# A change to a kernel

A Trainium2 kernel in raw Bass. Each change is traced through the code before it is run; then its result is given, and at the end why.

## The inputs

From the reference program:

~~~python
kernel_name = 'mk_sandwich_d1_jaxref_r4_bc5a52'
~~~

The reference program's inputs, by name, type and shape:

~~~text
L0_attn_x: float32 [8, 512, 512]
L0_attn_Wq: float32 [512, 512]
L0_attn_bq: float32 [512]
L0_attn_Wk: float32 [128, 512]
L0_attn_bk: float32 [128]
L0_attn_Wv: float32 [128, 512]
L0_attn_bv: float32 [128]
L0_attn_Wo: float32 [512, 512]
L0_attn_bo: float32 [512]
L0_ffn_wa: float32 [512, 16]
L0_ffn_rg: float32 [16, 512, 256]
L0_ffn_rgb: float32 [16, 256]
L0_ffn_rw1: float32 [16, 512, 256]
L0_ffn_rb1: float32 [16, 256]
L0_ffn_rw2: float32 [16, 256, 512]
L0_ffn_rb2: float32 [16, 512]
L0_ffn_sg: float32 [2, 512, 256]
L0_ffn_sgb: float32 [2, 256]
L0_ffn_sw1: float32 [2, 512, 256]
L0_ffn_sb1: float32 [2, 256]
L0_ffn_sw2: float32 [2, 256, 512]
L0_ffn_sb2: float32 [2, 512]
~~~

## The kernel

This version passes the check below. Parts that the changes do not touch are left out, as marked.

~~~python
import numpy as np
import concourse.bass as bass
from concourse import mybir
from contextlib import ExitStack
from itertools import islice
F32 = mybir.dt.float32
F32R = mybir.dt.float32r
BF16 = mybir.dt.bfloat16
I32 = mybir.dt.int32
ALU = mybir.AluOpType
ACT = mybir.ActivationFunctionType
AX = mybir.AxisListType
B, T, D = 8, 512, 512
NQ, NKV, HD, GROUP = 16, 4, 32, 4
E, F, SH = 16, 256, 2
NT = B * T // 128
NS = 2 * NT + E - 1
NSLOT = 7
XW = 516
EPS = 1e-5
SCALE = float(HD) ** -0.5
class Engine:
    def __init__(self, sem):
        self.sem, self.count, self.seen, self.todo = sem, 0, {}, []
    def __call__(self, fn, *waits, signal=True):
        self.wait(*waits)
        if not signal:
            self.todo.append(fn)
            return None
        self.count += 1
        self.todo.append(lambda e, s=self.sem: fn(e).then_inc(s, 1))
        return (self.sem, self.count)
    def wait(self, *waits):
        for sem, value in waits:
            if self.seen.get(id(sem), 0) < value:
                self.seen[id(sem)] = value
                self.todo.append(lambda e, s=sem, v=value: e.wait_ge(s, v))
    def dma(self, stream, fn, *waits):
        self.wait(*waits)
        self.todo.append(lambda e, s=stream.sem: fn(e).then_inc(s, 16))
        stream.count += 16
        return (stream.sem, stream.count)
    def run(self, e):
        for fn in self.todo:
            fn(e)
class Stream:
    def __init__(self, sem):
        self.sem, self.count = sem, 0
    def all(self):
        return (self.sem, self.count)
class Slots:
    def __init__(self, n):
        self.n, self.at, self.free, self.busy = n, -1, [[] for _ in range(n)], [False] * n
    def take(self):
        self.at += 1
        while self.busy[self.at % self.n]:
            assert not all(self.busy)
            self.at += 1
        i = self.at % self.n
        self.busy[i] = True
        return i
    def done(self, i, tokens):
        self.free[i], self.busy[i] = tokens, False
def interleave(*threads):
    live = [[g, w, 0.0] for g, w in threads]
    while live:
        for t in list(live):
            t[2] += t[1]
            while t[2] >= 1.0:
                t[2] -= 1.0
                try:
                    next(t[0])
                except StopIteration:
                    live.remove(t)
                    break
def program(nc, x, wq, bq, wk, bk, wv, bv, wo, bo, wa, w1, b1, w2, b2, rb, trig, trigk, sel, out):
    XT = nc.dram_tensor("xt_scratch", [NT, 128, 1024], F32, kind="Internal").ap()
    XN = nc.dram_tensor("xn_scratch", [NT, 128, D], F32, kind="Internal").ap()
    X1 = nc.dram_tensor("x1_scratch", [NT, 128, D], F32, kind="Internal").ap()
    XS = nc.dram_tensor("xs_scratch", [NS * 128, XW], F32, kind="Internal").ap()
    YS = nc.dram_tensor("ys_scratch", [NS * 128, D], F32, kind="Internal").ap()
    x_t = x.rearrange("b (i p) d -> (b i) p d", p=128)
    out_t = out.rearrange("b (i p) d -> (b i) p d", p=128)
    ctx = ExitStack()
    with ctx:
        def sem(name):
            return ctx.enter_context(nc.semaphore(name))
        pe, act, dve, pool, sp = (Engine(sem(n)) for n in ("s_pe", "s_act", "s_dve", "s_pool", "s_sp"))
        bank = [ctx.enter_context(nc.psum_tensor(f"bank{i}", [128, 512], F32)) for i in range(8)]
        oh = ctx.enter_context(nc.sbuf_tensor("oh", [128, 2, NT, E], BF16))
        pw = ctx.enter_context(nc.sbuf_tensor("pw", [128, 2, NT], F32))
        iw = ctx.enter_context(nc.sbuf_tensor("iw", [128, 4, E], F32))
        ident = ctx.enter_context(nc.sbuf_tensor("ident", [128, 128], F32))
        ones = ctx.enter_context(nc.sbuf_tensor("ones", [2, 128], F32R))
        mhalf = ctx.enter_context(nc.sbuf_tensor("mhalf", [128, 4], F32))
        def here():
            return -(-nc.sbuf_base // 32) * 32
        t_i0 = pool(lambda e: e.memset(ident[:, :], 0.0))
        t_id = pool(lambda e: e.affine_select(out=ident[:, :], in_=ident[:, :], compare_op=ALU.not_equal,
                                              fill=1.0, base=0, pattern=[[-1, 128]], channel_multiplier=1), t_i0)
        t_mh = pool(lambda e: e.memset(mhalf[:, :], -0.5))
        t_iw = pool(lambda e: e.iota(iw[:, :, :], pattern=[[0, 4], [-1, E]], base=E, channel_multiplier=0,
                                     allow_small_or_imprecise_dtypes=True))
        def split(src, hi, lo, w, hi_free=()):
            th = act(lambda e: e.activation(hi, src, ACT.Copy), *w, *hi_free)
            tl = dve(lambda e: e.tensor_tensor(lo, src, hi, ALU.subtract), th)
            return th, tl
        actx = ExitStack()
        with actx:
            def sb(name, shape, dt=F32):
                return actx.enter_context(nc.sbuf_tensor(name, shape, dt))
# ... lines 112 to 126 left out
            NP = 5
            P = sb("P", [128, NP, 512])
# ... lines 129 to 134 left out
            bv_s = sb("bv_s", [2, 128], F32R)
            bst = sb("bst", [128, 4, 6])
            mv = sb("mv", [128, 4, 2])
            ve = sb("ve", [128, 4])
            rs = sb("rs", [128, 4])
            high = here()
            wo_s = sb("wo_s", [128, 2, 4, 512], F32R)
# ... lines 142 to 144 left out
            yT = sb("yT", [128, 2, 4, 512])
            den = sb("den", [16, 2, 512])
            rc = sb("rc", [48, 512], F32R)
            ynr = sb("ynr", [128, 2, 512], F32R)
            af = sb("af", [128, 4, E])
            kk = sb("kk", [128, 4, E])
            rr = sb("rr", [128, 4, 1])
            pp = sb("pp", [128, 2, 4, 1])
            zero = sb("zero", [128, XW // 4])
            last4 = sb("last4", [128, 4], I32)
            bst2 = sb("bst2", [128, 6])
            mv2 = sb("mv2", [128, 2])
            ve2 = sb("ve2", [128, 1])
            rs2 = sb("rs2", [128, 1])
            xr = sb("xr", [128, 512])
            x1 = sb("x1", [128, 512])
            xn = yn = sb("xn", [128, 512])
            xt2 = ynr
            d_x = Stream(sem("d_x"))
            x_first = sp.dma(d_x, lambda e: e.dma_start(xin[:, :, :], x[0].rearrange("(i p) d -> p i d", p=128)))
            ld = [Stream(sem(f"ld{i}")) for i in range(8)]
            flat = yT[:, :, :, :].rearrange("p a b c -> p a (b c)")
            pf = P[:, :, :].rearrange("p a b -> p (a b)")
            for dst, src in ((bq_s[:, :], bq), (bk_s[:, :], bk), (cs[:, :, :], trig), (ck[:, :, :], trigk)):
                t_c = sp.dma(ld[0], lambda e, d=dst, s=src: e.dma_start(d, s))
            def load_split(n, a, dst, src):
                tl = sp.dma(ld[n], lambda e: e.dma_start(a, src))
                th = act(lambda e: e.activation(dst(0), a, ACT.Copy), tl)
                return dve(lambda e: e.tensor_tensor(dst(1), a, dst(0), ALU.subtract), th)
            load_split(1, pf[:, 0:512], lambda h: wv_s[:, h, :, :].rearrange("p a b -> p (a b)"), wv)
            load_split(2, pf[:, 512:1024], lambda h: wk_s[:, h, :, :].rearrange("p a b -> p (a b)"), wk)
# ... lines 176 to 178 left out
            for m, (dst, src, n) in enumerate(((bv_s, bv, 128), (bo_s, bo, 512))):
# ... lines 180 to 183 left out
                th = act(lambda e, a=a, r=row: e.activation(r, a, ACT.Copy), tl, *w)
                t1 = dve(lambda e, a=a, r=row, q=q: e.tensor_tensor(q, a, r, ALU.subtract), th)
                t2 = act(lambda e, d=dst, q=q: e.activation(d[0:2, :], q, ACT.Copy), t1)
                t3 = act(lambda e, d=dst, r=row: e.activation(d[0:1, :], r[0:1, :], ACT.Copy), t2)
            tl = sp.dma(ld[7], lambda e: e.dma_start(xn[0:48, :], sel))
            t_w = act(lambda e: e.activation(sel_s[:, :, :].rearrange("p a b -> p (a b)"), xn[0:48, :], ACT.Copy), tl)
            t_rc0 = dve(lambda e: e.memset(rc[:, :].bitcast(F32), 0.0), t_w, (dve.sem, dve.count))
            t_ones = dve(lambda e: e.memset(ones[:, :].bitcast(F32), 1.0))
            t_v1 = dve(lambda e: e.memset(Vs[:, :, :, :, 32:33], 1.0))
            t_km = dve(lambda e: e.memset(Ks[96:97, :, :, :].bitcast(F32), -1.0))
            t_m0 = pool(lambda e: e.memset(msk[:, :], 0.0))
            t_msk = pool(lambda e: e.affine_select(out=msk[:, 384:512], in_=msk[:, 384:512], compare_op=ALU.is_ge,
                                                   fill=-1e30, base=0, pattern=[[-1, 128]], channel_multiplier=1), t_m0)
            t_zero = pool(lambda e: e.memset(zero[:, :], 0.0))
            t_l4 = pool(lambda e: e.iota(last4[:, :], pattern=[[0, 4]], base=2 * NT * 128, channel_multiplier=1))
            setup = [t_c, t_w, t_rc0, t_ones, t_v1, t_km, t_id, t_mh]
            m_bank = bank[2:5]
            G = Slots(2)
            M = Slots(3)
            U = Slots(2)
            Y = Slots(1)
            PS = Slots(NP)
            YR = Slots(2)
            d_q = [Stream(sem(f"d_q{i}")) for i in range(2)]
            d_k = [Stream(sem(f"d_k{i}")) for i in range(2)]
            d_m = [Stream(sem(f"d_m{i}")) for i in range(2)]
            d_y = [Stream(sem(f"d_y{i}")) for i in range(2)]
            d_xr = Stream(sem("d_xr"))
            d_st = [Stream(sem(f"d_st{i}")) for i in range(B)]
            xin_free = []
            xT_free, st_free, rp_free = [], [], []
# ... lines 215 to 219 left out
            xT_ok = {}
            def products(ps, n, lhs, rhs, waits, first=True, last_=True):
                tok = None
                for k in range(n):
                    for j, (a, b_) in enumerate(((0, 0), (0, 1), (1, 0))):
                        s, e_ = first and k == 0 and j == 0, last_ and k == n - 1 and j == 2
                        tok = pe(lambda e, l=lhs(a, k), r=rhs(b_, k), s=s, z=e_: e.matmul(ps, l, r, start=s, stop=z),
                                 *waits, signal=e_)
                        waits = ()
                return tok
            def prep(b):
                t_l = x_first if b == 0 else sp.dma(
                    d_x, lambda e: e.dma_start(xin[:, :, :], x[b].rearrange("(i p) d -> p i d", p=128)), *xin_free)
                yield
# ... lines 234 to 282 left out
            def rope_a(pa, ra, ba, tab, n, t_p):
                o = slice(0, n)
                for j in range(2):
                    t = dve(lambda e, j=j: e.scalar_tensor_tensor(rp[o, j, :], pa[ra, :], ba, tab[ra, j, :], ALU.add, ALU.mult),
                            t_p, *rp_free)
                return t
            def rope_b(pb, rb_, bb, tab, n, t_p):
                o = slice(0, n)
                t = None
                for j in range(2):
                    w = [t] if t else []
                    t1 = dve(lambda e, j=j: e.scalar_tensor_tensor(tmp[o, :], pb[rb_, :], bb, tab[rb_, 1 - j, :],
                                                                 ALU.add, ALU.mult), t_p, *w)
                    t = dve(lambda e, j=j: e.tensor_tensor(rp[o, j, :], rp[o, j, :], tmp[o, :],
                                                           ALU.add if j else ALU.subtract), t1)
                return t1, t
# ... lines 299 to 344 left out
                def reduce(m, parts, t_p):
                    for h, i, at in parts:
                        n = 128 * (i + 1)
                        o = 4 * (h % 4) + i
                        t_m = dve(lambda e, at=at, o=o, n=n: e.tensor_tensor_reduce(
                            out=m_bank[m][:, at:at + n], in0=m_bank[m][:, at:at + n], in1=msk[:, 512 - n:512], scale=1.0,
                            scalar=-3e38, op0=ALU.add, op1=ALU.max, accum_out=mx[:, mb, o:o + 1]),
                            t_p, t_msk, *mx_free[mb])
                    M.done(m, [t_m])
                    return t_m
# ... lines 355 to 429 left out
                def bass_strided(P_, p, step):
                    if step == 256:
                        return P_[:, p, :].rearrange("p (a b) -> p a b", a=2)[:, :, 0:128]
                    return P_[:, p, :].rearrange("p (a b) -> p a b", a=4)[:, 0:4:3, :]
# ... lines 434 to 452 left out
            def bc(a):
                return a.to_broadcast([128, 4, E])
# ... lines 455 to 562 left out
            def chain(*gens):
                for g in gens:
                    yield from g
            def schedule(b, g):
# ... lines 567 to 579 left out
                return side
            tails = None
            interleave((chain(prep(0), proj(0, 0), maxima(0, 0)), 1))
            for b in range(B):
                if b:
                    tails = tail(b - 1)
                for g in range(4):
                    side = schedule(b, g)
                    if tails is not None:
                        n = 13
                        side.append((islice(tails, n), n))
                    interleave((heads(b, g), 1), *[(q, n / 14) for q, n in side])
                if tails is not None:
                    interleave((tails, 1))
            interleave((value(*carry.pop()), 1))
            proj_end = [(xT_free[0]), rp_free[0], st_free[0]]
            heads_end = [(pe.sem, pe.count), (act.sem, act.count), (dve.sem, dve.count), (pool.sem, pool.count)] + \
                [d.all() for d in d_y]
            interleave((tail(B - 1), 1))
            attention_done = [(pe.sem, pe.count), (act.sem, act.count), (dve.sem, dve.count), (pool.sem, pool.count),
                              *[d.all() for d in d_st]] + [d.all() for d in d_y]
        fctx = ExitStack()
        with fctx:
            def sb(name, shape, dt=F32):
                return fctx.enter_context(nc.sbuf_tensor(name, shape, dt))
            base = here()
            wr = sb("wr", [128, 3, 3072])
            ws = sb("ws", [128, SH, 2, 3072], F32R)
            ring = nc.alloc_sbuf_tensor_at("ring", [128, NSLOT, 3072], F32, offset=base)
            acc = sb("acc", [128, NT, 512])
            comb = sb("comb", [128, NT, E])
            cmb2 = sb("cmb2", [128, NT, E])
            wst = sb("wst", [128, 3072])
            bs = sb("bs", [2, SH, 1024], F32R)
            rb_s = sb("rb_s", [48, 512], F32R)
            b2r = sb("b2r", [16, 512])
            xg = nc.alloc_sbuf_tensor_at("xg", [128, 2, 1024], F32, offset=here())
            xt = sb("xt", [128, 2, 1024], F32R)
            xs = sb("xs", [128, 2, 2, XW])
            gl = sb("gl", [128, 2, 256])
            hb = sb("hb", [128, 2, 256])
            hr = nc.alloc_sbuf_tensor_at("hr", [128, 2, 2, 256], F32, offset=here())
            hT = sb("hT", [128, 2, 2, 256], F32R)
            cT = sb("cT", [16, 2, 128])
            pos = sb("pos", [128, 2, NT], I32)
            tab = sb("tab", [1, 3, 80], I32)
            ohs = sb("ohs", [48, 80])
            ohj = sb("ohj", [48, 2, 128], F32R)
            pidx = sb("pidx", [48, 1])
            upper = sb("upper", [128, 128], BF16)
            one_b = sb("one_b", [128, 128], BF16)
            start = attention_done
            GU, TR, OU = Slots(3), Slots(2), Slots(3)
            d_w = Stream(sem("d_w"))
            w_free, w_ok = [*start], []
            for x_ in range(SH):
                t0 = sp.dma(d_w, lambda e, x_=x_: e.dma_start(wst[:, 0:2048], w1[x_]), *w_free)
                t0 = sp.dma(d_w, lambda e, x_=x_: e.dma_start(wst[:, 2048:3072], w2[x_]))
                for j in range(6):
                    c_ = slice(512 * j, 512 * (j + 1))
                    th = act(lambda e, x_=x_, c_=c_: e.activation(ws[:, x_, 0, c_], wst[:, c_], ACT.Copy), t0, *start)
                    tl = dve(lambda e, x_=x_, c_=c_: e.tensor_tensor(ws[:, x_, 1, c_], wst[:, c_], ws[:, x_, 0, c_], ALU.subtract), th)
                w_free = [tl]
            w_ok.append(tl)
            bw = wst[0:2, 0:1024]
            for x_ in range(SH):
                t0 = sp.dma(d_w, lambda e, x_=x_: e.dma_start(bw[:, 0:512], b1[x_]), *w_free)
                t0 = sp.dma(d_w, lambda e, x_=x_: e.dma_start(bw[:, 512:1024], b2[x_]))
                th = act(lambda e, x_=x_: e.activation(bs[:, x_, :], bw, ACT.Copy), t0)
                tb = dve(lambda e, x_=x_: e.tensor_tensor(wst[0:2, 1024:2048], bw, bs[:, x_, :], ALU.subtract), th)
                tb = act(lambda e, x_=x_: e.activation(bs[:, x_, :], wst[0:2, 1024:2048], ACT.Copy), tb)
                tb = act(lambda e, x_=x_: e.activation(bs[0:1, x_, :], bw[0:1, :], ACT.Copy), tb)
                w_free = [tb]
            w_ok.append(tb)
            t0 = sp.dma(d_w, lambda e: e.dma_start(wst[0:48, 0:512], rb), *w_free)
            t0 = sp.dma(d_w, lambda e: e.dma_start(b2r[:, :], b2[SH:SH + E, 0, :]), *start)
            th = act(lambda e: e.activation(rb_s[:, :], wst[0:48, 0:512], ACT.Copy), t0)
            tb = dve(lambda e: e.tensor_tensor(wst[32:48, 512:1024], wst[32:48, 0:512], rb_s[32:48, :], ALU.subtract), th)
            t_rb = act(lambda e: e.activation(rb_s[32:48, :], wst[32:48, 512:1024], ACT.Copy), tb)
            def prods(ps, n, lhs, rhs, waits, first=True):
                for k in range(n):
                    for j, (a, b_) in enumerate(((0, 0), (0, 1), (1, 0))):
                        pe(lambda e, l=lhs(a, k), r=rhs(b_, k), s=(first and k == 0 and j == 0): e.matmul(
                            ps, l, r, start=s, stop=False), *waits, signal=False)
                        waits = ()
            def pwb(n):
                return pw[:, n, :].rearrange("p (t o) -> p t o", o=1).to_broadcast([128, NT, E])
            t = dve(lambda e: e.tensor_tensor(comb[:, :, :], oh[:, 0, :, :], pwb(0), ALU.mult), *start)
            t = dve(lambda e: e.tensor_tensor(cmb2[:, :, :], oh[:, 1, :, :], pwb(1), ALU.mult), *start)
            t_comb = dve(lambda e: e.tensor_tensor(comb[:, :, :], comb[:, :, :], cmb2[:, :, :], ALU.add), t)
            rt = {}
            def router():
                fl = wr[:, 0, :]
                ca, cb, rk = fl[:, 0:512], fl[:, 512:1024], fl[:, 1024:1536]
                cmp_, io, sm = fl[:, 1536:2816], wr[:, 1, 0:1280], wr[:, 1, 1280:2048]
                v3 = lambda a: a.rearrange("p (t e) -> p t e", e=E)
                mb = wr[:, 1, 2048:2304].bitcast(BF16)
                t_u = pool(lambda e: e.memset(upper[:, :], 1.0), *start)
                t_u = pool(lambda e: e.affine_select(out=upper[:, :], in_=upper[:, :], compare_op=ALU.is_gt, fill=0.0,
                                                     base=0, pattern=[[1, 128]], channel_multiplier=-1), t_u)
                t_o = pool(lambda e: e.memset(one_b[:, :], 1.0), *start)
                t_io = pool(lambda e: e.iota(io[:, 0:512], pattern=[[0, E], [128, 32]], base=0, channel_multiplier=0,
                                             allow_small_or_imprecise_dtypes=True), *start)
                t_pi = pool(lambda e: e.iota(pidx[0:16, :], pattern=[[0, 1]], base=0, channel_multiplier=1,
                                             allow_small_or_imprecise_dtypes=True), t_io)
                t_pj = pool(lambda e: e.iota(pidx[32:48, :], pattern=[[0, 1]], base=0, channel_multiplier=1,
                                             allow_small_or_imprecise_dtypes=True), t_pi)
                t_m = dve(lambda e: e.tensor_tensor(mb, oh[:, 0, :, :].rearrange("p t e -> p (t e)"),
                                                    oh[:, 1, :, :].rearrange("p t e -> p (t e)"), ALU.add), *start)
                g0 = GU.take()
                t_r = pe(lambda e: e.matmul(bank[g0][:, :], upper[:, :], mb, start=True, stop=True), t_m, t_u, *start)
                g1 = GU.take()
                t_c = pe(lambda e: e.matmul(bank[g1][:, :], one_b[:, :], mb, start=True, stop=True), t_o)
                yield
                t_rk = dve(lambda e: e.tensor_copy(rk, bank[g0][:, :]), t_r)
                t = dve(lambda e: e.tensor_copy(ca, bank[g1][:, :]), t_c)
                t = dve(lambda e: e.tensor_tensor(rk, rk, ca, ALU.subtract), t, t_rk)
                GU.done(g0, [t_rk])
                GU.done(g1, [t])
                yield
                src, dst = ca, cb
                for st_ in (1, 2, 4, 8, 16):
                    n = st_ * E
                    t1 = dve(lambda e, dst=dst, src=src, n=n: e.tensor_tensor(dst[:, n:512], src[:, n:512], src[:, 0:512 - n], ALU.add), t)
                    t = dve(lambda e, dst=dst, src=src, n=n: e.tensor_copy(dst[:, 0:n], src[:, 0:n]), t1)
                    src, dst = dst, src
# ... lines 706 to 776 left out
            def load(t):
                if t < NT:
                    s = t % 2
                    xt_ok[t] = sp.dma(d_xt[s], lambda e: e.dma_start(xt[:, s, :].bitcast(F32), XT[t]), *xt_free[s])
            def load_rows(t):
                if t < NT:
                    s = t % 2
                    for n in range(2):
                        xs_ok[t] = sp.dma(d_xs[s], lambda e, n=n: e.dma_start(xs[:, s, n, 0:512], XN[t]), *xs_free[s])
            def turn(n, t_h):
                q = n % 2
                r = TR.take()
                for k in range(2):
                    t_p = pe(lambda e, k=k: e.transpose(bank[3 + r][:, k * 128:(k + 1) * 128], hb[:, q, k * 128:(k + 1) * 128],
                                                   ident[:, :]), t_h, *TR.free[r], signal=k == 1)
                state["hb"][q] = [t_p]
                th = act(lambda e: e.activation(hT[:, q, 0, :], bank[3 + r][:, 0:256], ACT.Copy), t_p, *state["hT"][q])
                tl = dve(lambda e: e.tensor_tensor(hT[:, q, 1, :], bank[3 + r][:, 0:256], hT[:, q, 0, :], ALU.subtract), th)
                TR.done(r, [tl])
                return tl
            def shared():
# ... lines 798 to 801 left out
                N = SH * NT
                ups, turns = {}, {}
                out_bank = {}
                for n in range(N + 2):
# ... lines 806 to 825 left out
                    if 0 <= n - 2 < N:
# ... lines 827 to 845 left out
                        if x_ == SH - 1:
                            t_p = pe(lambda e, ps=ps, c=c: e.matmul(ps[:, :], cT[:, c, :], b2r[:, :], start=False, stop=True), t_ct, t0)
                            ct_free[c] = [t_p]
                            s = t % 2
                            while t not in xs_ok:
                                yield
                            t_a = dve(lambda e, ps=ps, t=t, s=s: e.tensor_tensor(acc[:, t, :], ps[:, :], xs[:, s, 0, 0:512], ALU.add),
                                      t_p, xs_ok[t], *start)
                            OU.done(o, [t_a])
                            for k in range(2):
                                t_w = dve(lambda e, s=s, k=k, t=t: e.tensor_copy(xs[:, s, k, 512:513], pw[:, k, t:t + 1]), *xs_free[s])
                            rows[t] = (t_a, t_w)
                            yield
                    else:
                        yield
            rows = {}
            def spread():
                for t in range(NT):
                    while t not in rows or "pos" not in rt:
                        yield
                    s = t % 2
                    t_a, t_w = rows[t]
                    for k in range(2):
                        tok = pool.dma(d_sc[s], lambda e, s=s, k=k, t=t: e.indirect_dma_start(
                            XS, bass.IndirectOffsetOnAxis(ap=pos[:, k, t:t + 1], axis=0), xs[:, s, k, :], None),
                            rt["pos"], t_w, xs_ok[t])
                    xs_free[s] = [tok, t_a]
                    load_rows(t + 2)
                    yield
            t_xp = dve(lambda e: e.memset(xs[:, :, :, 513:XW], 0.0), *start)
            t_oz = dve(lambda e: e.memset(ohs[:, :], 0.0), *start)
            t_pz = dve(lambda e: e.memset(ohj[:, :, :].bitcast(F32), 0.0), *start)
            interleave((router(), 1), (shared(), 1), (spread(), 1))
            moved = [d.all() for d in d_sc]
            shared_end = [(pe.sem, pe.count), (dve.sem, dve.count), (act.sem, act.count)]
            d_wr = [Stream(sem(f"d_wr{i}")) for i in range(8)]
            d_xr2 = [Stream(sem(f"d_xr2{i}")) for i in range(4)]
            d_ys = [Stream(sem(f"d_ys{i}")) for i in range(3)]
            xr3 = xs[:, :, :, :].rearrange("p a b c -> p (a b) c")
            yo = wst[:, 0:1536].rearrange("p (a b) -> p a b", a=3)
            xr_free, yo_free, ohj_free = [[*shared_end]] * 4, [[*shared_end]] * 3, [[t_pz]] * 2
            xr_ok, wr_ok, tile_up, slot_of = {}, {}, {}, {}
            xg_free = [[*shared_end]] * 2
            hT_free = [[*shared_end]] * 2
            last_w2 = {}
            def fetch_w(j):
                if j >= NS:
                    return
                def go(e):
                    ex = e.value_load(tab[0:1, 0, j:j + 1], min_val=0, max_val=E - 1)
                    sl = e.value_load(tab[0:1, 1, j:j + 1], min_val=0, max_val=NSLOT - 1)
                    fl = e.value_load(tab[0:1, 2, j:j + 1], min_val=0, max_val=1)
                    go.v = (ex, sl, fl)
                    return e.dma_start(ring[:, bass.ds(sl, 1), 0:2048], w1[bass.ds(ex + SH, 1)], cond=fl)
                def go2(e):
                    ex, sl, fl = go.v
                    go.v = None
                    return e.dma_start(ring[:, bass.ds(sl, 1), 2048:3072], w2[bass.ds(ex + SH, 1)], cond=fl)
                free = [last_w2[j - NSLOT]] if j >= NSLOT else shared_end if j >= 3 else []
                sp.dma(d_wr[j % 8], go, rt["tab"], *free)
                wr_ok[j] = sp.dma(d_wr[j % 8], go2)
            def fetch_x(j):
                if j >= NS:
                    return
                s = j % 4
                xr_ok[j] = sp.dma(d_xr2[s], lambda e: e.dma_start(xr3[:, s, :], XS[128 * j:128 * j + 128, :]),
                                  *xr_free[s], *moved)
            xg_ok, hh, tt = {}, {}, {}
            for j in range(NSLOT):
                if j < 4:
                    fetch_x(j)
                fetch_w(j)
            reg = {}
            for j in range(-1, NS + 2):
                if j + 1 < NS:
                    n = j + 1
                    s, q = n % 4, n % 2
                    r = TR.take()
                    for k in range(4):
                        t_p = pe(lambda e, s=s, r=r, k=k: e.transpose(bank[3 + r][:, k * 128:(k + 1) * 128],
                                                       xr3[:, s, k * 128:(k + 1) * 128], ident[:, :]),
                                 xr_ok[n], *TR.free[r], *shared_end, signal=k == 3)
                    xg_ok[n] = act(lambda e, q=q, r=r: e.activation(xg[:, q, 0:512], bank[3 + r][:, :], ACT.Copy), t_p, *xg_free[q])
                    TR.done(r, [xg_ok[n]])
                    t_oh = dve(lambda e, q=q, n=n: e.tensor_copy(ohj[0:16, q, :], ohs[0:16, n:n + 1].to_broadcast([16, 128])),
                               rt["ohs"], *ohj_free[q])
                    t_oh = dve(lambda e, q=q, n=n: e.tensor_copy(ohj[32:48, q, :], ohs[32:48, n:n + 1].to_broadcast([16, 128])))
                    tt[n] = t_oh
                    def getreg(e, n=n):
                        reg[n] = e.value_load(tab[0:1, 1, n:n + 1], min_val=0, max_val=NSLOT - 1)
                    pe.wait(rt["tab"])
                    pe.todo.append(getreg)
                if 0 <= j < NS:
                    q = j % 2
                    g = GU.take()
                    ps = bank[g]
                    for k in range(4):
                        pe(lambda e, q=q, k=k, ps=ps, j=j: e.matmul(ps[:, :].rearrange("p (o n) -> p o n", o=1), xg[:, q, 128 * k:128 * k + 128],
                                              ring[:, bass.ds(reg[j], 1), 512 * k:512 * k + 512],
                                              start=k == 0, stop=False), xg_ok[j], wr_ok[j], *GU.free[g], signal=False)
                    t_p = pe(lambda e, ps=ps, q=q: e.matmul(ps[:, :], ohj[:, q, :], rb_s[:, :], start=False, stop=True), tt[j], t_rb)
                    xg_free[q] = ohj_free[q] = [t_p]
                    t_g = act(lambda e, ps=ps, q=q: e.activation(gl[:, q, :], ps[:, 0:256], ACT.Gelu), t_p, *state["gl"][q])
                    t_h = dve(lambda e, ps=ps, q=q: e.tensor_tensor(hb[:, q, :], ps[:, 256:512], gl[:, q, :], ALU.mult),
                              t_g, *state["hb"][q])
                    state["gl"][q] = [t_h]
                    GU.done(g, [t_h])
                    hh[j] = t_h
                if 0 <= j - 1 < NS:
                    m = j - 1
                    q = m % 2
                    r = TR.take()
                    for k in range(2):
                        t_p = pe(lambda e, q=q, r=r, k=k: e.transpose(bank[3 + r][:, k * 128:(k + 1) * 128], hb[:, q, k * 128:(k + 1) * 128],
                                                       ident[:, :]), hh[m], *TR.free[r], signal=k == 1)
                    state["hb"][q] = [t_p]
                    tt[-1 - m] = act(lambda e, q=q, r=r: e.activation(hr[:, q, 0, :], bank[3 + r][:, 0:256], ACT.Copy), t_p, *hT_free[q])
                    TR.done(r, [tt[-1 - m]])
                if 0 <= j - 2 < NS:
                    m = j - 2
                    q, s = m % 2, m % 3
                    o = OU.take()
                    ps = bank[5 + o]
                    for k in range(2):
                        t_p = pe(lambda e, q=q, k=k, ps=ps, m=m: e.matmul(ps[:, :].rearrange("p (o n) -> p o n", o=1), hr[:, q, 0, 128 * k:128 * k + 128],
                                                    ring[:, bass.ds(reg[m], 1), 2048 + 512 * k:2048 + 512 * k + 512],
                                                    start=k == 0, stop=k == 1), tt[-1 - m], *OU.free[o], signal=k == 1)
                    pe.todo.append(lambda e, m=m: reg.pop(m))
                    hT_free[q] = [t_p]
                    last_w2[m] = t_p
                    t_y = dve(lambda e, ps=ps, s=s, m=m: e.tensor_scalar(yo[:, s, :], ps[:, :], xr3[:, m % 4, 512:513], None, ALU.mult),
                              t_p, *yo_free[s])
                    OU.done(o, [t_y])
                    xr_free[m % 4] = [t_y]
                    yo_free[s] = [sp.dma(d_ys[s], lambda e, s=s, m=m: e.dma_start(YS[128 * m:128 * m + 128, :], yo[:, s, :]), t_y)]
                    fetch_w(m + NSLOT)
                    fetch_x(m + 4)
            stored = [d.all() for d in d_ys]
            routed_end = [(pe.sem, pe.count), (dve.sem, dve.count)]
            bst = sb("bst3", [128, 2, 6])
            mv = sb("mv3", [128, 2, 2])
            ve = sb("ve3", [128, 2])
            rs = sb("rs3", [128, 2])
            zx = wr[:, :, :].rearrange("p a b -> p (a b)")
            d_g = [[Stream(sem(f"d_g{i}{k}")) for i in range(4)] for k in range(2)]
            g1, g2 = {}, {}
            def gather(t, k, *w):
                return pool.dma(d_g[k][t % 4], lambda e: e.indirect_dma_start(
                    acc[:, t, :], None, YS, bass.IndirectOffsetOnAxis(ap=pos[:, k, t:t + 1], axis=0),
                    compute_op=ALU.add), *w)
            g_free = [[], [], [], []]
            for t in range(NT + 3):
                if t < NT:
                    s = t % 4
                    g1[t] = gather(t, 0, *stored, *g_free[s])
                if 0 <= t - 3 < NT:
                    g2[t - 3] = gather(t - 3, 1, g1[t - 3])
                    g_free[(t - 3) % 4] = [g2[t - 3]]
            d_z4 = [Stream(sem(f"d_z4{i}")) for i in range(4)]
            z_free = [[*routed_end]] * 4
            d_o4 = [Stream(sem(f"d_o4{i}")) for i in range(4)]
            for t in range(NT):
                s, q = t % 4, t % 2
                a = acc[:, t, :]
                z = zx[:, 512 * s:512 * s + 512]
                t_l = sp.dma(d_z4[s], lambda e, z=z, t=t: e.dma_start(z, X1[t]), *z_free[s])
                t1 = dve(lambda e, a=a, bst=bst, q=q: e.bn_stats(bst[:, q, :], a), g2[t])
                t1 = dve(lambda e, mv=mv, bst=bst, q=q: e.bn_aggr(mv[:, q, :], bst[:, q, :]), t1)
                t1 = dve(lambda e, ve=ve, mv=mv, q=q: e.tensor_scalar(ve[:, q:q + 1], mv[:, q, 1:2], EPS, None, ALU.add), t1)
                t1 = pool(lambda e, rs=rs, ve=ve, q=q: e.tensor_tensor(rs[:, q:q + 1], ve[:, q:q + 1], mhalf[:, 0:1], ALU.pow), t1)
                t1 = dve(lambda e, a=a, mv=mv, rs=rs, q=q: e.tensor_scalar(a, a, mv[:, q, 0:1], rs[:, q:q + 1], ALU.subtract, ALU.mult), t1)
                t1 = dve(lambda e, a=a, z=z: e.tensor_tensor(a, a, z, ALU.add), t1, t_l)
                z_free[s] = [t1]
                sp.dma(d_o4[s], lambda e, a=a, t=t: e.dma_start(out_t[t], a), t1)
            for d in d_o4:
                sp.todo.append(lambda e, d=d: e.wait_ge(d.sem, d.count))
        block = ctx.enter_context(nc.Block())
        @block.sync
        def _(e):
            sp.run(e)
        @block.scalar
        def _(e):
            act.run(e)
        @block.vector
        def _(e):
            dve.run(e)
        @block.gpsimd
        def _(e):
            pool.run(e)
        @block.tensor
        def _(e):
            pe.run(e)
def kernel(**inputs):
# ... lines 1039 to 1041 left out
    A = "L0_attn_"
    S = "L0_ffn_"
    def halves(w, heads):
        return w.reshape((heads, 2, 16) + w.shape[1:])
    def chunks(w):
        return np.ascontiguousarray(w.reshape(-1, 128, w.shape[-1]).transpose(1, 0, 2).reshape(128, -1))
# ... lines 1048 to 1051 left out
    th = (np.float32(10000.0) ** (np.float32(-2.0) * np.arange(16, dtype=np.float32) / np.float32(32))).astype(np.float32)
    ang = (np.arange(1, T + 1, dtype=np.float32)[:, None] * th).astype(np.float32).astype(np.float64)
    cs = np.stack([np.cos(ang), np.sin(ang)]).astype(np.float32).transpose(2, 0, 1)
    sel = np.zeros((48, 4, 128), np.float32)
# ... lines 1056 to 1058 left out
    def two(v):
        return np.ascontiguousarray(np.broadcast_to(v[..., None, :], v.shape[:-1] + (2, v.shape[-1])))
# ... lines 1061 to 1067 left out
    ins = {
# ... lines 1069 to 1073 left out
        "trig": np.repeat(cs, 8, axis=0), "trigk": np.tile(np.repeat(cs, 4, axis=0), (2, 1, 1)), "sel": sel.reshape(48, 512),
# ... lines 1075 to 1077 left out
    for name, v in ins.items():
        v = np.ascontiguousarray(v)
        arrays["in_" + name] = v
        args.append(nc.dram_tensor("in_" + name, v.shape, mybir.dt.from_np(v.dtype), kind="ExternalInput").ap())
    args.append(nc.dram_tensor("out_0", (B, T, D), mybir.dt.float32, kind="ExternalOutput").ap())
# ... lines 1083 to 1086 left out
~~~

## The check

Each version is built for the chip and then run in the instruction-level simulator with its race detector on. The run must end, and the outputs must be finite and agree with the reference within bounds. A version can fail by a data race, a semaphore race, a deadlock, NaN or inf, wrong values, a read of memory that it has not written, or a refusal by the build. The simulator fills memory that was never written with NaN and refuses most reads of bytes that still belong to an earlier tile.

## Change 1, to the kernel above

~~~diff
--- before.py
+++ after.py
@@ -78,7 +78,7 @@
     XN = nc.dram_tensor("xn_scratch", [NT, 128, D], F32, kind="Internal").ap()
     X1 = nc.dram_tensor("x1_scratch", [NT, 128, D], F32, kind="Internal").ap()
     XS = nc.dram_tensor("xs_scratch", [NS * 128, XW], F32, kind="Internal").ap()
-    YS = nc.dram_tensor("ys_scratch", [NS * 128, D], F32, kind="Internal").ap()
+    YT = nc.dram_tensor("yt_scratch", [2 * NT * 128 + NS * 128, D], F32, kind="Internal").ap()
     x_t = x.rearrange("b (i p) d -> (b i) p d", p=128)
     out_t = out.rearrange("b (i p) d -> (b i) p d", p=128)
     ctx = ExitStack()
@@ -151,7 +151,6 @@
             rr = sb("rr", [128, 4, 1])
             pp = sb("pp", [128, 2, 4, 1])
             zero = sb("zero", [128, XW // 4])
-            last4 = sb("last4", [128, 4], I32)
             bst2 = sb("bst2", [128, 6])
             mv2 = sb("mv2", [128, 2])
             ve2 = sb("ve2", [128, 1])
@@ -195,7 +194,6 @@
             t_msk = pool(lambda e: e.affine_select(out=msk[:, 384:512], in_=msk[:, 384:512], compare_op=ALU.is_ge,
                                                    fill=-1e30, base=0, pattern=[[-1, 128]], channel_multiplier=1), t_m0)
             t_zero = pool(lambda e: e.memset(zero[:, :], 0.0))
-            t_l4 = pool(lambda e: e.iota(last4[:, :], pattern=[[0, 4]], base=2 * NT * 128, channel_multiplier=1))
             setup = [t_c, t_w, t_rc0, t_ones, t_v1, t_km, t_id, t_mh]
             m_bank = bank[2:5]
             G = Slots(2)
@@ -608,7 +606,6 @@
             ring = nc.alloc_sbuf_tensor_at("ring", [128, NSLOT, 3072], F32, offset=base)
             acc = sb("acc", [128, NT, 512])
             comb = sb("comb", [128, NT, E])
-            cmb2 = sb("cmb2", [128, NT, E])
             wst = sb("wst", [128, 3072])
             bs = sb("bs", [2, SH, 1024], F32R)
             rb_s = sb("rb_s", [48, 512], F32R)
@@ -626,6 +623,11 @@
             ohs = sb("ohs", [48, 80])
             ohj = sb("ohj", [48, 2, 128], F32R)
             pidx = sb("pidx", [48, 1])
+            wd = sb("wd", [128, 2, NT, 2])
+            own = sb("own", [128, 80])
+            wcol = sb("wcol", [128, 4])
+            pcol = sb("pcol", [128, 4])
+            idx = sb("idx", [128, 4], I32)
             upper = sb("upper", [128, 128], BF16)
             one_b = sb("one_b", [128, 128], BF16)
             start = attention_done
@@ -664,9 +666,15 @@
                         waits = ()
             def pwb(n):
                 return pw[:, n, :].rearrange("p (t o) -> p t o", o=1).to_broadcast([128, NT, E])
+            cmb2 = wr[:, 2, 0:NT * E].rearrange("p (t e) -> p t e", e=E)
             t = dve(lambda e: e.tensor_tensor(comb[:, :, :], oh[:, 0, :, :], pwb(0), ALU.mult), *start)
             t = dve(lambda e: e.tensor_tensor(cmb2[:, :, :], oh[:, 1, :, :], pwb(1), ALU.mult), *start)
             t_comb = dve(lambda e: e.tensor_tensor(comb[:, :, :], comb[:, :, :], cmb2[:, :, :], ALU.add), t)
+            t_wi = pool(lambda e: e.iota(wd[:, :, :, 1], pattern=[[NT * 128, 2], [128, NT]], base=1, channel_multiplier=1,
+                                         allow_small_or_imprecise_dtypes=True), *start)
+            t_own = pool(lambda e: e.iota(own[:, :], pattern=[[128, 80]], base=2 * NT * 128 + 1, channel_multiplier=1,
+                                          allow_small_or_imprecise_dtypes=True), *start)
+            t_wd = dve(lambda e: e.tensor_copy(wd[:, :, :, 0], pw[:, :, :]), *start)
             rt = {}
             def router():
                 fl = wr[:, 0, :]
@@ -853,7 +861,8 @@
                                       t_p, xs_ok[t], *start)
                             OU.done(o, [t_a])
                             for k in range(2):
-                                t_w = dve(lambda e, s=s, k=k, t=t: e.tensor_copy(xs[:, s, k, 512:513], pw[:, k, t:t + 1]), *xs_free[s])
+                                t_w = dve(lambda e, s=s, k=k, t=t: e.tensor_copy(xs[:, s, k, 512:514], wd[:, k, t, :]),
+                                          t_wd, t_wi, *xs_free[s])
                             rows[t] = (t_a, t_w)
                             yield
                     else:
@@ -872,7 +881,7 @@
                     xs_free[s] = [tok, t_a]
                     load_rows(t + 2)
                     yield
-            t_xp = dve(lambda e: e.memset(xs[:, :, :, 513:XW], 0.0), *start)
+            t_xp = dve(lambda e: e.memset(xs[:, :, :, 514:XW], 0.0), *start)
             t_oz = dve(lambda e: e.memset(ohs[:, :], 0.0), *start)
             t_pz = dve(lambda e: e.memset(ohj[:, :, :].bitcast(F32), 0.0), *start)
             interleave((router(), 1), (shared(), 1), (spread(), 1))
@@ -883,6 +892,7 @@
             d_ys = [Stream(sem(f"d_ys{i}")) for i in range(3)]
             xr3 = xs[:, :, :, :].rearrange("p a b c -> p (a b) c")
             yo = wst[:, 0:1536].rearrange("p (a b) -> p a b", a=3)
+            idx_free, wcol_free = [[]] * 4, [[]] * 4
             xr_free, yo_free, ohj_free = [[*shared_end]] * 4, [[*shared_end]] * 3, [[t_pz]] * 2
             xr_ok, wr_ok, tile_up, slot_of = {}, {}, {}, {}
             xg_free = [[*shared_end]] * 2
@@ -910,7 +920,7 @@
                 s = j % 4
                 xr_ok[j] = sp.dma(d_xr2[s], lambda e: e.dma_start(xr3[:, s, :], XS[128 * j:128 * j + 128, :]),
                                   *xr_free[s], *moved)
-            xg_ok, hh, tt = {}, {}, {}
+            xg_ok, hh, tt, t_ix = {}, {}, {}, {}
             for j in range(NSLOT):
                 if j < 4:
                     fetch_x(j)
@@ -927,6 +937,14 @@
                                  xr_ok[n], *TR.free[r], *shared_end, signal=k == 3)
                     xg_ok[n] = act(lambda e, q=q, r=r: e.activation(xg[:, q, 0:512], bank[3 + r][:, :], ACT.Copy), t_p, *xg_free[q])
                     TR.done(r, [xg_ok[n]])
+                    t_c = dve(lambda e, s=s: e.tensor_copy(wcol[:, s:s + 1], xr3[:, s, 512:513]), xr_ok[n],
+                              *shared_end, *wcol_free[s])
+                    t_i = dve(lambda e, s=s, n=n: e.tensor_scalar(pcol[:, s:s + 1], xr3[:, s, 513:514], 0.0, own[:, n:n + 1],
+                                                        ALU.is_equal, ALU.mult), t_own)
+                    t_ix[n] = dve(lambda e, s=s: e.scalar_tensor_tensor(idx[:, s:s + 1], xr3[:, s, 513:514], -1.0,
+                                                                   pcol[:, s:s + 1], ALU.add, ALU.add), t_i, *idx_free[s])
+                    xr_free[s] = [t_p, t_ix[n]]
+                    fetch_x(n + 4)
                     t_oh = dve(lambda e, q=q, n=n: e.tensor_copy(ohj[0:16, q, :], ohs[0:16, n:n + 1].to_broadcast([16, 128])),
                                rt["ohs"], *ohj_free[q])
                     t_oh = dve(lambda e, q=q, n=n: e.tensor_copy(ohj[32:48, q, :], ohs[32:48, n:n + 1].to_broadcast([16, 128])))
@@ -973,51 +991,59 @@
                     pe.todo.append(lambda e, m=m: reg.pop(m))
                     hT_free[q] = [t_p]
                     last_w2[m] = t_p
-                    t_y = dve(lambda e, ps=ps, s=s, m=m: e.tensor_scalar(yo[:, s, :], ps[:, :], xr3[:, m % 4, 512:513], None, ALU.mult),
+                    u = m % 4
+                    t_y = dve(lambda e, ps=ps, s=s, u=u: e.tensor_scalar(yo[:, s, :], ps[:, :], wcol[:, u:u + 1], None, ALU.mult),
                               t_p, *yo_free[s])
                     OU.done(o, [t_y])
-                    xr_free[m % 4] = [t_y]
-                    yo_free[s] = [sp.dma(d_ys[s], lambda e, s=s, m=m: e.dma_start(YS[128 * m:128 * m + 128, :], yo[:, s, :]), t_y)]
+                    wcol_free[u] = [t_y]
+                    t_s = pool.dma(d_ys[s], lambda e, s=s, u=u: e.indirect_dma_start(
+                        YT, bass.IndirectOffsetOnAxis(ap=idx[:, u:u + 1], axis=0), yo[:, s, :], None), t_y, t_ix[m])
+                    yo_free[s] = idx_free[u] = [t_s]
                     fetch_w(m + NSLOT)
-                    fetch_x(m + 4)
             stored = [d.all() for d in d_ys]
-            routed_end = [(pe.sem, pe.count), (dve.sem, dve.count)]
+            routed_end = [(pe.sem, pe.count), (dve.sem, dve.count), *[d.all() for d in d_wr]]
             bst = sb("bst3", [128, 2, 6])
             mv = sb("mv3", [128, 2, 2])
             ve = sb("ve3", [128, 2])
             rs = sb("rs3", [128, 2])
-            zx = wr[:, :, :].rearrange("p a b -> p (a b)")
-            d_g = [[Stream(sem(f"d_g{i}{k}")) for i in range(4)] for k in range(2)]
-            g1, g2 = {}, {}
-            def gather(t, k, *w):
-                return pool.dma(d_g[k][t % 4], lambda e: e.indirect_dma_start(
-                    acc[:, t, :], None, YS, bass.IndirectOffsetOnAxis(ap=pos[:, k, t:t + 1], axis=0),
-                    compute_op=ALU.add), *w)
-            g_free = [[], [], [], []]
-            for t in range(NT + 3):
+            NF = 4
+            zx = wr[:, :, :].rearrange("p a b -> p (a b)")[:, 0:NF * 3 * 512].rearrange("p (s k d) -> p s k d", s=NF, k=3)
+            d_z = [[Stream(sem(f"d_z{i}{k}")) for i in range(NF)] for k in range(3)]
+            d_o = [Stream(sem(f"d_o{i}")) for i in range(NF)]
+            z_free = [[*routed_end] for _ in range(NF)]
+            YT_t = YT[0:2 * NT * 128, :].rearrange("(k i p) d -> k i p d", k=2, p=128)
+            in_ok = {}
+            def fetch(t):
                 if t < NT:
-                    s = t % 4
-                    g1[t] = gather(t, 0, *stored, *g_free[s])
-                if 0 <= t - 3 < NT:
-                    g2[t - 3] = gather(t - 3, 1, g1[t - 3])
-                    g_free[(t - 3) % 4] = [g2[t - 3]]
-            d_z4 = [Stream(sem(f"d_z4{i}")) for i in range(4)]
-            z_free = [[*routed_end]] * 4
-            d_o4 = [Stream(sem(f"d_o4{i}")) for i in range(4)]
-            for t in range(NT):
-                s, q = t % 4, t % 2
-                a = acc[:, t, :]
-                z = zx[:, 512 * s:512 * s + 512]
-                t_l = sp.dma(d_z4[s], lambda e, z=z, t=t: e.dma_start(z, X1[t]), *z_free[s])
-                t1 = dve(lambda e, a=a, bst=bst, q=q: e.bn_stats(bst[:, q, :], a), g2[t])
-                t1 = dve(lambda e, mv=mv, bst=bst, q=q: e.bn_aggr(mv[:, q, :], bst[:, q, :]), t1)
-                t1 = dve(lambda e, ve=ve, mv=mv, q=q: e.tensor_scalar(ve[:, q:q + 1], mv[:, q, 1:2], EPS, None, ALU.add), t1)
-                t1 = pool(lambda e, rs=rs, ve=ve, q=q: e.tensor_tensor(rs[:, q:q + 1], ve[:, q:q + 1], mhalf[:, 0:1], ALU.pow), t1)
-                t1 = dve(lambda e, a=a, mv=mv, rs=rs, q=q: e.tensor_scalar(a, a, mv[:, q, 0:1], rs[:, q:q + 1], ALU.subtract, ALU.mult), t1)
-                t1 = dve(lambda e, a=a, z=z: e.tensor_tensor(a, a, z, ALU.add), t1, t_l)
-                z_free[s] = [t1]
-                sp.dma(d_o4[s], lambda e, a=a, t=t: e.dma_start(out_t[t], a), t1)
-            for d in d_o4:
+                    s = t % NF
+                    in_ok[t] = [sp.dma(d_z[2][s], lambda e: e.dma_start(zx[:, s, 2, :], X1[t]), *z_free[s])]
+                    for k in range(2):
+                        in_ok[t].append(sp.dma(d_z[k][s], lambda e, k=k: e.dma_start(zx[:, s, k, :], YT_t[k, t]), *stored))
+            def last():
+                for t in range(NF):
+                    fetch(t)
+                for t in range(NT):
+                    s, q = t % NF, t % 2
+                    a = acc[:, t, :]
+                    tx, ty0, ty1 = in_ok[t]
+                    t1 = pool(lambda e, s=s: e.tensor_tensor(zx[:, s, 1, :], zx[:, s, 0, :], zx[:, s, 1, :], ALU.add), ty0, ty1)
+                    t1 = dve(lambda e, a=a, s=s: e.tensor_tensor(a, a, zx[:, s, 1, :], ALU.add), t1)
+                    t2 = dve(lambda e, a=a, bst=bst, q=q: e.bn_stats(bst[:, q, :], a), t1)
+                    t2 = dve(lambda e, mv=mv, bst=bst, q=q: e.bn_aggr(mv[:, q, :], bst[:, q, :]), t2)
+                    t2 = dve(lambda e, ve=ve, mv=mv, q=q: e.tensor_scalar(ve[:, q:q + 1], mv[:, q, 1:2], EPS, None, ALU.add), t2)
+                    yield
+                    t1 = pool(lambda e, rs=rs, ve=ve, q=q: e.tensor_tensor(rs[:, q:q + 1], ve[:, q:q + 1], mhalf[:, 0:1], ALU.pow), t2)
+                    yield
+                    t1 = dve(lambda e, a=a, mv=mv, rs=rs, q=q: e.tensor_scalar(a, a, mv[:, q, 0:1], rs[:, q:q + 1], ALU.subtract, ALU.mult), t1)
+                    t1 = dve(lambda e, a=a, s=s: e.tensor_tensor(a, a, zx[:, s, 2, :], ALU.add), t1, tx)
+                    z_free[s] = [t1]
+                    yield
+                    sp.dma(d_o[s], lambda e, a=a, t=t: e.dma_start(out_t[t], a), t1)
+                    fetch(t + NF)
+                    yield
+            for _ in last():
+                pass
+            for d in d_o:
                 sp.todo.append(lambda e, d=d: e.wait_ge(d.sem, d.count))
         block = ctx.enter_context(nc.Block())
         @block.sync
~~~

### Trace

1. Hunks in order.
 - `YS` becomes `YT`, 2·32·128 + 79·128 = 18304 rows.
 - `last4` and its iota go.
 - `cmb2` moves from its own tensor to `wr[:, 2, 0:512]`.
 - `wd`, `own`, `wcol`, `pcol`, `idx` are added.
 - Pool iotas fill `wd[..., 1]` and `own`; a Vector copy fills `wd[..., 0]`.
 - `t_w` writes two columns, 512:514, and the `t_xp` memset shrinks to 514:516.
 - The routed loop copies weight and index out of `xr3`, frees `xr3` early, and moves `fetch_x(n + 4)` up.
 - The output store becomes an indirect scatter on the Pool queue.
 - `routed_end` gains the `d_wr` streams.
 - The two accumulating gathers become plain loads into `zx`, summed by Pool and Vector.

2. Removed names. No printed line reads `last4`, `t_l4` or `YS` after the change. Lines of tail and prep are left out, so a reader there cannot be seen; printed evidence shows none. Per-partition space: 2048 bytes go, 512 + 320 + three small columns come. Growth is negative.

3. `cmb2` in slot 2 of `wr`. Does anything overwrite it before `t_comb` reads it? The printed router uses `wr[:, 0, :]` and `wr[:, 1, 0:2304]` only; lines 706 to 776 are left out. `ring` shares `base`, so slot 2 is the same bytes, and `fetch_w(j)` for j < 3 has no `free` wait. It does wait `rt["tab"]`. The table comes from the router, whose first Vector step `t_m` follows `t_comb` on Vector, and `t_rk` and later steps follow that. The exact last writer is unseen, but it derives from counts later than `t_comb`. The write of `cmb2` itself waits `*start`, hence the attention phase.

4. Index values. `wd[p, k, t, 1]` = 1 + 4096k + 128t + p, from 1 to 8192. `own[p, n]` = 8193 + 128n + p. A real row has column 513 nonzero: `is_equal` gives 0, `mult` gives 0, then x − 1 + 0 = 4096k + 128t + p. A padding row has 0: pcol = own, idx = 8192 + 128n + p. For n = 78, p = 127 that is 18303, the last row of 18304. All are exact in fp32, below 2^24. No index repeats within a scatter, as the Trainium skill demands of indirect scatters: real rows hold distinct (k, token) pairs, and padding rows distinct (n, p).
 Padding rests on XS being zero-filled across all 516 columns. The fill is in left-out lines; `zero` is `[128, XW // 4]`, a size that divides a whole row of 516. No printed line contradicts it.

5. `wd` writers. Pool writes the odd elements and Vector the even ones with no order between them. Do they touch shared bytes? Element [.., 0] and [.., 1] are separate 4-byte words, so no. `t_w` waits `t_wi` and `t_wd`, so both are written before the read. `xs[:, s, k, 512:514]` and `wd[:, k, t, :]` are both [128, 2]. The memset now begins at 514, beyond these columns. The scatter waits `t_w`, a Vector count later than `t_xp`, so columns 514:516 are written too.

6. Early release of `xr3`. At j = −1, n = 0, s = 0: PE transposes wait `xr_ok[0]` and end in `t_p`; Vector runs `t_c`, `t_i`, `t_ix[0]`. Then `xr_free[0] = [t_p, t_ix[0]]` and `fetch_x(4)`. Does `t_p` still mean the transpose? No other assignment lies between, so yes. Remaining readers of `xr3[0]`: `t_y` formerly, now `wcol`. `t_c` precedes `t_ix` on Vector, so the later count covers it. At n = 75, `fetch_x(79)` returns; 79 ≥ NS.

7. `wcol` lifetime. `t_c` at n overwrites column n % 4, last read by `t_y[n − 4]`. In trip j = n − 1 the newest finished m is j − 3 = n − 4, so `wcol_free` holds exactly that token. For the read, `t_y[m]` has no direct wait on `t_c[m]`. The Trainium skill warns that a same-engine read after write is not safe by itself. Here `t_y` waits the PE product, which waits `tt[-1 - m]`, which waits transposes behind `hh[m]`, a Vector count later than `t_c[m]`. The chain orders it. `pcol` is read behind an explicit wait on `t_i`.

8. Scatter semaphores. m = 0, 1, 2 take `d_ys[0..2]`; m = 3 reuses stream 0. `t_y[3]` waits `yo_free[0]` = 16 and the scatter of m = 3 waits `t_y[3]`, so one is in flight per stream. `t_ix[4]` waits the scatter of m = 0, stream 0 at 16; could m = 3 add to it first? `t_y[3]` is later than `t_ix[4]` on Vector (trips j = 5 and j = 3), so it cannot.

9. Deadlock check on SP. In trip j it queues `fetch_x(j + 5)`, then `fetch_w(j + 5)`. The first needs transpose j + 1 and `t_ix[j + 1]`; the latter needs the scatter of j − 3, whose `t_y` came in the previous trip. PE before transpose j + 1 needs weights up to j − 1, queued by trip j − 6 or the prologue. Pool needs only `t_y` and `t_ix[m]`. At j = 20: rows 25, transpose 21, scatter 17, weights ≤ 19. All lie earlier, so no cycle forms.

10. Operand rules. `tensor_scalar` takes an immediate 0.0 and an fp32 column, `scalar_tensor_tensor` an immediate and two [128, 1] SBUF inputs starting at partition 0, so the quadrant hazard does not arise. Pool touches only SBUF in the new add. The indirect scatter is issued from GpSimd, where the skill places it.

11. Final pass. `zx` covers 4·3·512 = 6144 of 9216 floats of `wr`, ring slots 0 and 1. Could a late weight load or a PE read still use them? `z_free` starts as `routed_end`: PE, Vector, and now every `d_wr` total. The two YT loads carry only `*stored`, but SP has already waited `z_free[s]` for the X1 load just before. `stored` holds all three `d_ys` totals, so every scatter has landed. Rows 0 to 8191 of YT are each written once by the real rows.

12. Tile t = 0: Pool adds after `ty0, ty1`; Vector adds to `acc[:, 0, :]` after Pool; stats wait each other; `pow` waits `t2`; normalise waits `pow`; the final add waits `tx`. `z_free[0]` then holds that Vector count, and `fetch(4)` waits it; Pool's reads precede it through the Vector wait. At t = 2, `ve[:, 0:1]` is rewritten after Vector had waited the `pow` of t = 0. `rs` is rewritten by Pool behind `t2` of t = 2, later than the normalise of t = 0. At t = 31 `fetch(35)` does nothing. `d_o` is awaited only at its totals, 8·16 = 128 each.

13. Meaning. `acc` held the shared output, the combine-weighted rows of `b2r` and `XN`; it now gains YT[0, t] + YT[1, t], the two weighted expert rows formerly gathered through `pos`. Only addition order changes.

14. Weighing: every suspicion closed on a printed line save the zero fill, unseen router lines and the unseen readers in tail and prep. The riskiest new access is the indirect scatter to YT through `idx`, closed by `t_y, t_ix[m]` and by the bound 18303. The forecast is a pass.

Verdict before the run: it passes the check (chance of passing: 82 in 100).

### Result

The version passed the check.

## Why change 1 passed

A near version failed with a data race:

~~~text
RaceCondition: Single-core race (core 0)
WRITE(wcol) without proper synchronization with prior op READ(wcol) which is DVE instruction #2170, but this WRITE is only synchronized with DVE instructions through #2165.
Prior Instruction I-12284 : DVE TensorScalarPtr wait:S[s_pe]>=2068 out=[dt.float32@wst_set:[[3072, 128], [1, 512]]] in=[dt.float32@bank7_set:[[512, 128], [1, 512]], dt.float32@wcol_set:[[4, 128], [1, 1]]] op0=AluOpType.mult reverse0=False op1=AluOpType.bypass reverse1=False apply_transpose=False is_tensor_scalar_addr=False is_scalar_tensor_tensor=False is_tensor_tensor_scan=False negate_second_output=False  update:S[s_dve]++1
[cut]
~~~

From that version to this one:

~~~diff
--- before.py
+++ after.py
@@ -893,5 +893,5 @@
             xr3 = xs[:, :, :, :].rearrange("p a b c -> p (a b) c")
             yo = wst[:, 0:1536].rearrange("p (a b) -> p a b", a=3)
-            idx_free = [[]] * 4
+            idx_free, wcol_free = [[]] * 4, [[]] * 4
             xr_free, yo_free, ohj_free = [[*shared_end]] * 4, [[*shared_end]] * 3, [[t_pz]] * 2
             xr_ok, wr_ok, tile_up, slot_of = {}, {}, {}, {}
@@ -938,5 +938,6 @@
                     xg_ok[n] = act(lambda e, q=q, r=r: e.activation(xg[:, q, 0:512], bank[3 + r][:, :], ACT.Copy), t_p, *xg_free[q])
                     TR.done(r, [xg_ok[n]])
-                    t_c = dve(lambda e, s=s: e.tensor_copy(wcol[:, s:s + 1], xr3[:, s, 512:513]), xr_ok[n], *shared_end)
+                    t_c = dve(lambda e, s=s: e.tensor_copy(wcol[:, s:s + 1], xr3[:, s, 512:513]), xr_ok[n],
+                              *shared_end, *wcol_free[s])
                     t_i = dve(lambda e, s=s, n=n: e.tensor_scalar(pcol[:, s:s + 1], xr3[:, s, 513:514], 0.0, own[:, n:n + 1],
                                                         ALU.is_equal, ALU.mult), t_own)
@@ -995,4 +996,5 @@
                               t_p, *yo_free[s])
                     OU.done(o, [t_y])
+                    wcol_free[u] = [t_y]
                     t_s = pool.dma(d_ys[s], lambda e, s=s, u=u: e.indirect_dma_start(
                         YT, bass.IndirectOffsetOnAxis(ap=idx[:, u:u + 1], axis=0), yo[:, s, :], None), t_y, t_ix[m])
~~~

The riskiest place is the reuse of `wcol`. Once the weight is copied out of `xr3`, that buffer is refilled early: `xr_free[s] = [t_p, t_ix[n]]` no longer names `t_y`. So `xr_ok[n]` proves the old rows were copied but says nothing about the later multiply that reads `wcol[:, u:u + 1]`. Column `n % 4` was last read by `t_y` of tile n − 4, queued one trip earlier. `wcol_free[u] = [t_y]` together with `*wcol_free[s]` on `t_c` makes Vector wait for that read before overwriting.

The near version lacks exactly those lines: its `t_c` waits only `xr_ok[n], *shared_end`. Its message names WRITE(wcol) against READ(wcol), DVE instruction #2170, with the writer synchronized only through #2165. The printed reader has a `bank7_set` input, a `wcol_set` scalar and `op0=AluOpType.mult`, which is `t_y`.

The deciding rule comes from the message: the checker does not accept Vector queue order alone for a write after a read. The skill page on VectorE measures a stale read after write without a semaphore, and says an unheld next op starts earlier than the pipe flush. It gives no write-after-read case of this kind, so harm on a chip is not run.

`idx` had its own wait, `*idx_free[s]`, in both versions.

The trace in hindsight. The forecast was right. Step 7 decided it: it found that `wcol_free` holds the token of tile n − 4, the very wait the near version lacks.

Step 9 is loose where it says "the latter needs the scatter of j − 3": that holds of `t_ix[j + 1]`, which waits `*idx_free[s]` (scatter 17 at j = 20, as listed), and not of `fetch_w(j + 5)`. `fetch_w(j + 5)` waits `last_w2[j - 2]`, a PE product, so the list lacks product 18. The absence of a cycle survives, since weights 18 to 20 were queued in earlier trips.

Steps 2, 3 and 4 leaned on left-out lines for other readers, the router's use of `wr`, and the zero fill of XS. The pass settles these for the simulator only.

To carry over. When a value is copied out of a buffer so that the buffer can be refilled early, check that a wait or an explicit drain covers the small copy's last reader before each reuse, even if writer and reader share the Vector engine.
